# A change to a kernel

A Trainium2 kernel in Tile. Each change is traced through the code before it is run; then its result is given, and at the end why.

## The inputs

The reference program's inputs, by name, type and shape:

~~~text
x: float32 [16, 128, 512]
ctx_1024: float32 [16, 2048, 512]
L0_xattn_wq: float32 [512, 512]
L0_xattn_bq: float32 [512]
L0_xattn_wk: float32 [512, 512]
L0_xattn_bk: float32 [512]
L0_xattn_wv: float32 [512, 512]
L0_xattn_bv: float32 [512]
L0_xattn_wo: float32 [512, 512]
L0_xattn_bo: float32 [512]
L0_attn_in_proj_w: float32 [2048, 512]
L0_attn_conv_w: float32 [1024, 4]
L0_attn_conv_b: float32 [1024]
L0_attn_x_proj_w: float32 [64, 1024]
L0_attn_dt_proj_w: float32 [1024, 32]
L0_attn_dt_proj_b: float32 [1024]
L0_attn_A_log: float32 [1024, 16]
L0_attn_D: float32 [1024]
L0_attn_out_proj_w: float32 [512, 1024]
L0_attn_mlp_w1: float32 [2048, 512]
L0_attn_mlp_b1: float32 [2048]
L0_attn_mlp_w2: float32 [512, 2048]
L0_attn_mlp_b2: float32 [512]
L0_attn_norm1_w: float32 [512]
L0_ffn_cond: float32 [4, 2048, 256]
L0_ffn_mask: float32 [4, 2048]
L0_ffn_W_shared: float32 [512, 512]
L0_ffn_W_expert: float32 [512, 512]
L0_ffn_W_gate: float32 [512, 7]
L0_ffn_bias: float32 [512]
~~~

## The kernel

This version passes the check below. Parts that the changes do not touch are left out, as marked.

~~~python
from contextlib import ExitStack
import concourse.bass as bass
import concourse.tile as tile
from concourse import mybir
from concourse._compat import with_exitstack
from concourse.masks import make_identity
FP = mybir.dt.float32
AF = mybir.ActivationFunctionType
ALU = mybir.AluOpType
AX = mybir.AxisListType
PSUM = bass.MemoryType.PSUM
DRAM = bass.MemoryType.DRAM
P = 128
B, NQ, D, S = 16, 128, 512, 2048
H, HD = 16, 32
KC = D // P
SB = S // 512
DI, DS, DTR = 1024, 16, 32
EC = DI // P
DFF = 2048
FC = DFF // P
GB = 2
GT = GB * NQ
WS = 6
MB = 2
MT = MB * NQ
NE = 7
NH = 4
@with_exitstack
def perceiver_layer(ctx: ExitStack, tc: tile.TileContext, a: dict, out: bass.AP):
    nc = tc.nc
    const = ctx.enter_context(tc.tile_pool(name="const", bufs=1))
    dram = ctx.enter_context(tc.tile_pool(name="dram", bufs=1, space=DRAM))
    ident = const.tile([P, P], FP, tag="ident", name="ident")
    make_identity(nc, ident)
    def const_in(name, shape):
        t = const.tile(shape, FP, tag=name, name=name)
        nc.gpsimd.dma_start(t, a[name])
        return t
    def row_in(pool, name):
        t = pool.tile([P, D], FP, tag=name, name=name)
        nc.gpsimd.dma_start(t, a[name].partition_broadcast(P))
        return t
    x1d = dram.tile([B, NQ, D], FP, tag="x1d", name="x1d")
    zd = [dram.tile([NQ, D], FP, tag=f"zd{b}", name=f"zd{b}") for b in range(B)]
    xnd = [dram.tile([NQ, D], FP, tag=f"xnd{b}", name=f"xnd{b}") for b in range(B)]
    bcd = [dram.tile([2 * DS, GT], FP, tag=f"bcd{g}", name=f"bcd{g}") for g in range(B // GB)]
    mv = const.tile([P, B, 2], FP, tag="mv", name="mv")
    rstd = const.tile([P, B], FP, tag="rstd", name="rstd")
    mvz = const.tile([P, B, 2], FP, tag="mvz", name="mvz")
    def moments(pool, dst, src):
        st = pool.tile([P, 6], FP, tag="st", name="st", bufs=4)
        nc.vector.bn_stats(st, src)
        nc.vector.bn_aggr(dst, st)
    def mean_square(pool, dst, m):
        n = m.shape[1]
        nc.vector.tensor_tensor(dst, m[:, :, 0], m[:, :, 0], ALU.mult)
        nc.vector.tensor_tensor(dst, dst, m[:, :, 1], ALU.add)
    def root_first(pool, src, eps):
        n = src.shape[1]
        v, y, t = (pool.tile([P, MB], FP, tag=k, name=k)[:, 0:n] for k in ("rv", "ry", "rt"))
        nc.vector.tensor_scalar_add(v, src, eps)
        return v, y, t
    def root_second(v, y, t):
        nc.scalar.activation(y, v, AF.Ln)
        nc.scalar.activation(y, y, AF.Exp, scale=-0.5)
    def root_third(dst, v, y, t):
        nc.vector.tensor_tensor(t, y, y, ALU.mult)
        nc.vector.tensor_tensor(t, t, v, ALU.mult)
        nc.vector.tensor_scalar(t, t, -0.5, 1.5, ALU.mult, ALU.add)
        nc.vector.tensor_tensor(dst, y, t, ALU.mult)
    def inv_sqrt(pool, dst, src, eps):
        r = root_first(pool, src, eps)
        root_second(*r)
        root_third(dst, *r)
    NG = B // GB
    NU = B * SB * 4
    LAG = 22
    NF = B // MB
    with ExitStack() as es:
        acon = es.enter_context(tc.tile_pool(name="acon", bufs=1))
        keep = es.enter_context(tc.tile_pool(name="keep", bufs=2))
        ssm = es.enter_context(tc.tile_pool(name="ssm", bufs=2))
        psum = es.enter_context(tc.tile_pool(name="psum", bufs=1, space=PSUM))
        att = es.enter_context(ExitStack())
        pool = att.enter_context(tc.tile_pool(name="att", bufs=2))
        es.enter_context(tc.manual_schedule())
        def acon_in(name, shape, src=None):
            t = acon.tile(shape, FP, tag=name, name=name)
            nc.gpsimd.dma_start(t, a[name] if src is None else src)
            return t
        banks = [psum.tile([P, 512], FP, tag=f"s{j}", name=f"bank{j}") for j in range(4)]
        avp = psum.tile([P, 4, P], FP, tag="av", name="avp")
        hst = [
            psum.tile([P, NH // 2, GT], FP, tag="h0", name="hst0"),
            ssm.tile([P, NH // 2, GT], FP, tag="h1", name="hst1", bufs=1),
        ]
        pa = psum.tile([P, 2, 256], FP, tag="pa", name="pa")
        pc = psum.tile([P, 2, 256], FP, tag="pc", name="pc")
# ... lines 100 to 106 left out
        wfac, cfac, held = {}, {}, {}
        def heads(ps):
            return ps.rearrange("p (k q) -> p k q", q=P)
        def halves(ps):
            return ps.rearrange("p (k q) -> p k q", q=256)
        def load_ctx(g, names=("c00", "c10", "c11", "c01")):
            for n in names:
                j, c = int(n[1]), int(n[2])
                t = pool.tile(
                    [P, 2, 256], FP, tag=n, name=f"{n}_{g}", bufs=1 if n == "c01" else 2
                )
                nc.sync.dma_start(
                    t,
                    a["ctxT"][g // SB, g % SB][
                        :, 2 * j : 2 * j + 2, c * 256 : (c + 1) * 256
                    ],
                )
                ctx_t[g, j, c] = t
        def load_w(i, b):
            for c in range(KC):
                t = ssm.tile([P, KC, P], FP, tag="ws", name=f"wqo{i}_{b}_{c}", bufs=WS)
                if i == 0:
                    nc.sync.dma_start(t, a["wqkvo"][i][:, :, c * P : (c + 1) * P])
                else:
                    nc.sync.dma_start(t.rearrange("p a b -> p (a b)"), a["wqkvo"][i][:, c, :])
                wts_in[i, b, c] = t
        def load_x(b):
            t = keep.tile([P, D], FP, tag="x", name=f"x{b}", bufs=4)
            nc.sync.dma_start(t, a["x"][b])
            xts[b] = t
        def reload_x(b):
            t = keep.tile([P, D], FP, tag="x", name=f"xn{b}", bufs=4)
            nc.sync.dma_start(t, xnd[b])
            xts[b] = t
        def split(u):
            return u // 16, u // 4 % 4, u % 4
        FACTORS = {
# ... lines 144 to 151 left out
        def load_factors(of, i):
            for o, j, name in ((0, 0, "a11"), (0, 1, "a12"), (1, 1, "a22"), (1, 0, "s3")):
                t = pool.tile([P, 2, 256], FP, tag=of + name, name=of + name, bufs=1)
                nc.sync.dma_start(
                    t, a["wqkvo"][i][:, 2 * j : 2 * j + 2, o * 256 : (o + 1) * 256]
                )
                wfac[of, name] = t
        def weight_sums(of):
            a11, a12, a22, s3 = (wfac[of, n] for n in ("a11", "a12", "a22", "s3"))
            for n in ("s1", "s2", "s4"):
                wfac[of, n] = pool.tile([P, 2, 256], FP, tag=of + n, name=of + n, bufs=1)
            s1, s2, s4 = (wfac[of, n] for n in ("s1", "s2", "s4"))
            nc.vector.tensor_tensor(s1, s3, a22, ALU.add)
            nc.vector.tensor_tensor(s2, s1, a11, ALU.subtract)
            nc.vector.tensor_tensor(s3, a11, s3, ALU.subtract)
            nc.vector.tensor_tensor(s4, a12, s2, ALU.subtract)
        def ctx_sums(g, names):
            b11, b12, b21, b22 = (ctx_t[g, j, c] for j in range(2) for c in range(2))
            for n in names:
                t = pool.tile([P, 2, 256], FP, tag=n, name=f"{n}_{g}", bufs=1)
                cfac[g, n] = t
                x, y = {
                    "t1": lambda: (b12, b11),
                    "t2": lambda: (b22, cfac[g, "t1"]),
                    "t3": lambda: (b22, b12),
                    "t4": lambda: (b21, cfac[g, "t2"]),
                }[n]()
                nc.gpsimd.tensor_tensor(t, x, y, ALU.subtract)
        def product(of, g, i, ps):
            w, x = FACTORS[i]
            w, x = wfac[of, w], ctx_t[g, *x] if isinstance(x, tuple) else cfac[g, x]
            l, m = (w, x) if of == "k" else (x, w)
            for r in range(2):
# ... lines 185 to 193 left out
        def k_sum(g, o, c, pc, x):
            for r in range(2):
                hg = 2 * o + r
                if (g, hg) not in kts:
                    kts[g, hg] = pool.tile(
# ... lines 199 to 207 left out
        def v_sum(g, o, c, pc, x):
            t = pool.tile([P, 2, 256], FP, tag=f"v{o}{c}", name=f"v{g}_{o}{c}", bufs=1)
            vts[g, o, c] = t
            if pc is None:
                nc.scalar.copy(t, x)
            else:
                nc.vector.tensor_tensor(t, pc, x, ALU.add)
        sums = {"k": k_sum, "v": v_sum}
        def x_products(of, g, ph, pa, pc):
            for i, ps in (((1, pa), (2, pc)), ((7, pa), (5, pc)))[ph]:
                product(of, g, i, ps)
        def hold(key, g, pa, tag):
            t = pool.tile([P, 2, 256], FP, tag=tag, name=f"{tag}{key}{g}", bufs=1)
            nc.scalar.copy(t, pa)
            held[key] = t
        def x_sums(of, g, ph, pa, pc):
            sums[of](g, ph, ph, pc, held[of])
        def y_products(of, g, ph, pa, pc):
            for i, ps in (((6, pa),), ((3, pc), (4, pa)))[ph]:
                product(of, g, i, ps)
        def y_sums(of, g, ph, pa, pc, tag="u2"):
            if ph == 0:
                hold(of + "u2", g, pa, tag)
            else:
                sums[of](g, 0, 1, pc, held[of + "u2"])
                sums[of](g, 1, 0, None, pa)
        def scores(u):
            b, sb, hg = split(u)
            for j in range(4):
                rows = slice(j * HD, (j + 1) * HD)
                nc.tensor.matmul(
                    banks[j], qts[b][rows, hg, :], kts[u // 4, hg][rows, :], start=True, stop=True
                )
            del kts[u // 4, hg]
        def maxima(u):
            b, sb, hg = split(u)
            for j in range(4):
                nc.vector.tensor_reduce(
                    stats[b][0][j][:, sb, hg : hg + 1], banks[j], AX.X, ALU.max, negate=True
                )
        def exps(u):
            b, sb, hg = split(u)
            nm, sm = stats[b]
            pr = pool.tile([P, 4, 512], FP, tag="pr", name=f"pr{u}", bufs=1)
# ... lines 252 to 261 left out
        def turn(u, i):
            ps = heads(banks[i])
            for j in range(4):
                nc.tensor.transpose(ps[:, j, :], prs[u][:, j, i * P : (i + 1) * P], ident)
            pT = pool.tile([P, 4, P], FP, tag="pT", name="pT", bufs=4)
            if i == 2:
                nc.vector.tensor_copy(pT, ps)
            else:
                nc.scalar.copy(pT, ps)
            pts[u, i] = pT
        def weighted(u):
# ... lines 273 to 287 left out
            if hg == 3:
                t = keep.tile([P, 4, P], FP, tag="avs", name=f"avs{b}_{sb}", bufs=4)
                nc.scalar.copy(t, avp)
                avs[b, sb] = t
        def moments_of(b):
            moments(keep, mv[:, b, :], xts[b])
            xts[b, "r"] = root_first(keep, mv[:, b, 1:2], 1e-5)
        def root_of(b):
            root_second(*xts[b, "r"])
        def normal(b):
            x = xts[b]
            root_third(rstd[:, b : b + 1], *xts.pop((b, "r")))
            xn = keep.tile([P, D], FP, tag="aT", name="xn", bufs=1)
            nc.vector.tensor_scalar(
                xn, x, mv[:, b, 0:1], rstd[:, b : b + 1], ALU.subtract, ALU.mult
            )
            nc.gpsimd.tensor_tensor(x, x, bo, ALU.add)
            xts[b, "n"] = xn
            nm = [keep.tile([P, SB, 4], FP, tag=f"nm{j}", name=f"nm{b}_{j}") for j in range(4)]
            sm = keep.tile([P, SB, H], FP, tag="sm", name=f"sm{b}")
            stats[b] = nm, sm
        def turned(b, ps):
            xn = xts.pop((b, "n"))
            for kc in range(KC):
                nc.tensor.transpose(heads(ps)[:, kc, :], xn[:, kc * P : (kc + 1) * P], ident)
            xnT = keep.tile([P, KC, P], FP, tag="fx", name="xnT")
            nc.vector.tensor_copy(xnT, heads(ps))
            xts[b, "t"] = xnT
        def queries(b, ps):
# ... lines 317 to 327 left out
            qT = pool.tile([P, KC, P], FP, tag="qT", name=f"qT{b}")
# ... lines 329 to 337 left out
        def joined(b):
            parts, sm = stats[b]
            nm = keep.tile([P, SB, H], FP, tag="nm", name=f"nm{b}")
            for j in range(4):
                nc.vector.tensor_copy(
                    nm.rearrange("p s (k j) -> p s k j", j=4)[:, :, :, j], parts[j]
                )
            lo = keep.tile([P, 1, H], FP, tag="lo", name="lo")
            flat = lo.rearrange("p a h -> p (a h)")
            nc.vector.tensor_reduce(flat, nm.rearrange("p s h -> p h s"), AX.X, ALU.min)
            nc.vector.tensor_tensor(nm, lo.to_broadcast([P, SB, H]), nm, ALU.subtract)
            stats[b] = nm, sm, lo, flat
        def shares(b):
            nc.scalar.activation(stats[b][0], stats[b][0], AF.Exp)
        def joined_last(b):
            nm, sm, lo, flat = stats[b]
            stats[b] = nm
            nc.vector.tensor_tensor(sm, sm, nm, ALU.mult)
            nc.vector.tensor_reduce(flat, sm.rearrange("p s h -> p h s"), AX.X, ALU.add)
            nc.vector.reciprocal(lo, lo)
            nc.vector.tensor_tensor(nm, nm, lo.to_broadcast([P, SB, H]), ALU.mult)
        fxs = {}
        def spread_out(b, sb):
            fx = keep.tile([P, H, HD], FP, tag="fx", name="fx")
            nc.gpsimd.tensor_copy(fx, stats[b][:, sb, :].unsqueeze(2).to_broadcast([P, H, HD]))
            fxs[b, sb] = fx.rearrange("p h d -> p (h d)")
        def scaled(b, sb, ps):
            fx = fxs.pop((b, sb))
            for hg in range(4):
                nc.tensor.transpose(heads(ps)[:, hg, :], fx[:, hg * P : (hg + 1) * P], ident)
            t = avs.pop((b, sb))
            if sb == 0:
                aT = keep.tile([P, KC, P], FP, tag="aT", name="aT", bufs=1)
                avs[b] = aT
                nc.vector.tensor_tensor(aT, t, heads(ps), ALU.mult)
            else:
                nc.vector.tensor_tensor(t, t, heads(ps), ALU.mult)
                nc.gpsimd.tensor_tensor(avs[b], avs[b], t, ALU.add)
        def out_proj(aT, b, ps):
            for kc in range(KC):
                wo = wts_in.pop((3, b, kc)).rearrange("p a b -> p (a b)")
                nc.tensor.matmul(ps, aT[:, kc, :], wo, start=(kc == 0), stop=(kc == KC - 1))
        def attended(b, ps):
            aT, x = avs.pop(b), xts[b]
            out_proj(aT, b, ps)
            nc.vector.tensor_tensor(x, x, ps, ALU.add)
            nc.sync.dma_start(x1d[b], x)
            moments_of(b)
# ... lines 386 to 393 left out
        def bt(t):
            return t.rearrange("p (b t) -> p b t", b=GB)
        def load_win(g, i):
            t = ssm.tile([P, KC, P], FP, tag="ws", name=f"win{g}_{i}", bufs=WS)
            nc.sync.dma_start(t, a["win"][i // 4][:, :, (i % 4) * P : (i % 4 + 1) * P])
            wts_in[g, i] = t
        def load_wout(g, i, ec):
            t = ssm.tile([P, KC, P], FP, tag="ws", name=f"wout{g}_{i}_{ec}", bufs=WS)
            nc.sync.dma_start(t.rearrange("p a b -> p (a b)"), a["wout"][:, ec, :])
            wts_in[g, i, ec] = t.rearrange("p a b -> p (a b)")
        def normed(b):
            x = xts[b]
            root_third(rstd[:, b : b + 1], *xts.pop((b, "r")))
            nc.vector.tensor_scalar(
                x, x, mv[:, b, 0:1], rstd[:, b : b + 1], ALU.subtract, ALU.mult
            )
        def z_turned(b, ps):
            g, i = divmod(b, GB)
            if i == 0:
                zTs[g] = ssm.tile([P, KC, GT], FP, tag="zT", name=f"zT{g}", bufs=1)
            for kc in range(KC):
                nc.tensor.transpose(heads(ps)[:, kc, :], xts[b][:, kc * P : (kc + 1) * P], ident)
            nc.sync.dma_start(xnd[b], xts.pop(b))
            nc.scalar.copy(zTs[g][:, :, i * NQ : (i + 1) * NQ], heads(ps))
        def in_proj(g, i, ps):
            w = wts_in.pop((g, i))
            for kc in range(KC):
                nc.tensor.matmul(
                    ps, w[:, kc, :], zTs[g][:, kc, :], start=(kc == 0), stop=(kc == KC - 1)
                )
        def x_part(g, ec, ps):
            ps = ps[:, 0:GT]
            in_proj(g, ec, ps)
            t = ssm.tile([P, GT], FP, tag="xa", name=f"xa{g}_{ec}", bufs=10)
# ... lines 428 to 441 left out
        def z_part(g, ec, ps):
            ps = ps[:, 0:GT]
            in_proj(g, EC + ec, ps)
            t = ssm.tile([P, GT], FP, tag="zs", name=f"zs{g}_{ec}", bufs=16)
            nc.scalar.copy(t, ps)
            zss[g, ec] = t
        def silu_first(g, ec, ts):
            v = ts[g, ec]
            t = ssm.tile([P, GT], FP, tag="sg", name="sg", bufs=5)
            nc.scalar.activation(t, v, AF.Abs)
            nc.scalar.activation(t, t, AF.Exp, scale=-1.0)
            nc.scalar.activation(t, t, AF.Ln, bias=1.0)
            sgs.append((v, t))
        def silu_second():
            for v, t in sgs:
                nc.vector.scalar_tensor_tensor(t, v, 0.0, t, ALU.min, ALU.subtract)
        def silu_third():
            for v, t in sgs:
                nc.scalar.activation(t, t, AF.Exp)
                nc.gpsimd.tensor_tensor(v, v, t, ALU.mult)
            sgs.clear()
        def x_proj(g, ps):
            ps = ps[0 : DTR + 2 * DS, 0:GT]
            for ec in range(EC):
                nc.tensor.matmul(
                    ps, xproj[:, ec, :], xas[g, ec], start=(ec == 0), stop=(ec == EC - 1)
                )
            xd = ssm.tile([DTR + 2 * DS, GT], FP, tag="xd", name=f"xd{g}", bufs=1)
            nc.vector.tensor_copy(xd, ps)
            nc.sync.dma_start(bcd[g], xd[DTR:, :])
            xds[g] = xd
        def load_bc(t, base):
            if 0 <= t < 32 * NG:
                g, q = t // 32, t % 4
                x = ssm.tile([P, NH, GT], FP, tag=f"bc{base}", name=f"bc{t}_{base}")
                rows = bcd[g][base + q * NH : base + (q + 1) * NH, :]
                nc.sync.dma_start(
                    x.rearrange("p n t -> p (n t)"),
                    rows.rearrange("n t -> (n t)").partition_broadcast(P),
                )
                bcs[t, base] = x
        def load_dtproj(g, ec):
            t = ssm.tile([DTR, P], FP, tag="dtw", name=f"dtw{g}_{ec}", bufs=1)
            nc.sync.dma_start(t, a["dtproj"][:, ec * P : (ec + 1) * P])
            dts[g, ec] = t
        def dt_first(g, ec, ps):
            ps = ps[:, 0:GT]
            nc.tensor.matmul(
                ps, dts[g, ec], xds[g][0:DTR, :], start=True, stop=True
            )
            e = ssm.tile([P, GT], FP, tag="e", name="e", bufs=1)
            nc.scalar.activation(e, ps, AF.Abs, bias=dtb[:, ec : ec + 1])
            nc.scalar.activation(e, e, AF.Exp, scale=-1.0)
            dt = ssm.tile([P, GT], FP, tag="dt", name="dt")
            nc.vector.tensor_scalar(dt, ps, dtb[:, ec : ec + 1], 0.0, ALU.add, ALU.max)
            u = ssm.tile([P, GT], FP, tag="u", name="u", bufs=1)
            nc.gpsimd.tensor_scalar(u, e, 1.0, 1.0, ALU.mult, ALU.add)
            dts[g, ec] = dt, e, u
        def dt_second(g, ec):
            dt, e, u = dts[g, ec]
            nc.vector.scalar_tensor_tensor(e, u, 1.0, e, ALU.subtract, ALU.subtract)
            l = ssm.tile([P, GT], FP, tag="l", name="l", bufs=1)
            nc.scalar.activation(l, u, AF.Ln)
            dts[g, ec] = dt, e, l
        def dt_third(g, ec):
            dt, e, u = dts[g, ec]
            nc.gpsimd.tensor_tensor(dt, dt, e, ALU.subtract)
            nc.gpsimd.tensor_tensor(dt, dt, u, ALU.add)
            dx = ssm.tile([P, GT], FP, tag="dx", name="dx")
            nc.gpsimd.tensor_tensor(dx, dt, xas[g, ec], ALU.mult)
            dts[g, ec] = dt, dx
        def inputs(g, r):
# ... lines 514 to 516 left out
            for i in range(2):
                w = ssm.tile([P, NH // 2, GT], FP, tag="w", name=f"w{i}", bufs=4)
                nc.gpsimd.tensor_tensor(
                    w,
                    dx.unsqueeze(1).to_broadcast([P, NH // 2, GT]),
                    bcs[g * 32 + r, 0][:, i * NH // 2 : (i + 1) * NH // 2, :],
                    ALU.mult,
                )
                wts[g, r].append(w)
        def anew(i):
            nc.vector.memset(hst[i].rearrange("p n (b t) -> p (n b) t", b=GB)[:, :, 0:1], 0.0)
        def decays(g, r, i):
            ec, q = divmod(r, 4)
            dt = dts[g, ec][0]
            for k in range(NH // 2):
                n = q * NH + i * NH // 2 + k
                nc.scalar.activation(
                    bt(hst[i][:, k, :])[:, :, 1:],
                    bt(dt)[:, :, 1:],
                    AF.Exp,
                    scale=aneg[:, ec, n : n + 1],
                )
            if q == 0 and i == 1:
                x = xas[g, ec]
                nc.scalar.activation(x, x, AF.Copy, scale=dskip[:, ec : ec + 1])
        def scan(g, r, i):
            ec, q = divmod(r, 4)
            w = wts[g, r][i]
            flat = w.rearrange("p n t -> p (n t)")
            nc.vector.tensor_tensor_scan(
                flat, hst[i].rearrange("p n t -> p (n t)"), flat, 0.0, ALU.mult, ALU.add
            )
            nc.vector.tensor_tensor(
# ... lines 550 to 553 left out
            elif (q, i) == (0, 1):
                s = ssm.tile([P, 2, GT], FP, tag="ysum", name="ysum", bufs=1)
                nc.gpsimd.tensor_tensor(s, ysum[g, ec], w, ALU.add)
                ysum[g, ec] = s
            else:
                s = ysum[g, ec]
                nc.gpsimd.tensor_tensor(s, s, w, ALU.add)
# ... lines 561 to 566 left out
        def projected(g, i, ps):
            b = g * GB + i
            x = xts.pop(b)
            for ec in range(EC):
                nc.tensor.matmul(
                    ps,
                    zss[g, ec][:, i * NQ : (i + 1) * NQ],
                    wts_in.pop((g, i, ec)),
                    start=(ec == 0),
                    stop=(ec == EC - 1),
                )
                if ec + WS < EC:
                    load_wout(g, i, ec + WS)
            nc.vector.tensor_tensor(x, x, ps, ALU.add)
            moments(keep, mvz[:, b, :], x)
            if b // MB == NF - 1:
                xrs[b] = x
            else:
                nc.sync.dma_start(zd[b], x)
            done.add(b)
        fpool, fcs, xrs, hss, mTs, fTs, accs, stage, done = [], {}, {}, {}, {}, {}, {}, {}, set()
        wfs, turn_of = {}, [0]
        def open_ffn():
            p = es.enter_context(tc.tile_pool(name="ffn", bufs=1))
            fpool.append(p)
            def put_in(name, src, shape):
                t = p.tile(shape, FP, tag=name, name=name)
                nc.sync.dma_start(t, src)
                fcs[name] = t
            turned_pair(0)
            load_wf(0, 1, 0)
            put_in("b1", a["b1"], [P, FC])
            load_wf(0, 1, 1)
        def load_rows():
            for name in ("b2", "fbias"):
                fcs[name] = fpool[0].tile([P, D], FP, tag=name, name=name)
                nc.sync.dma_start(fcs[name], a[name].partition_broadcast(P))
            for name, n in (("wg", NE), ("wsh", D)):
                fcs[name] = fpool[0].tile([P, KC, n], FP, tag=name, name=name)
                nc.sync.dma_start(fcs[name], a[name])
        def load_wex():
            fcs["wex"] = fpool[0].tile([P, KC, D], FP, tag="wex", name="wex")
            nc.sync.dma_start(fcs["wex"], a["wex"])
        def flat(ps):
            return ps.rearrange("p k q -> p (k q)")
        def bank():
            t = (banks[0], banks[1], flat(avp), flat(pa))[turn_of[0] % 4]
            turn_of[0] += 1
            return t
        def seqs(m):
            return [(i, m * MB + i) for i in range(MB)]
        def load_wf(m, k, q):
            for i in range(2):
                t = fpool[0].tile([P, 1024], FP, tag="wf", name=f"wf{m}_{k}_{q}_{i}", bufs=6)
                if k == 1:
                    t = t.rearrange("p (a b) -> p a b", b=256)
                    nc.sync.dma_start(t, a["w1"][q][:, :, i * 256 : (i + 1) * 256])
                else:
                    t = t.rearrange("p (a b) -> p a b", b=512)
                    nc.sync.dma_start(t, a["w2"][:, q * 4 + i * 2 : q * 4 + i * 2 + 2, :])
                wfs[m, k, q, i] = t
        def load_normw():
            fcs["normw"] = acon.tile([P, D], FP, tag="bo", name="normw")
            nc.sync.dma_start(fcs["normw"], a["normw"].partition_broadcast(P))
        def load_z(m):
            for i, b in seqs(m):
                assert b in done
                if m:
                    xrs[b] = fpool[0].tile([P, D], FP, tag="xr", name=f"xr{b}", bufs=4)
                else:
                    xrs[b] = keep.tile([P, D], FP, tag="x", name=f"xr{b}", bufs=4)
                nc.sync.dma_start(xrs[b], zd[b])
        def load_x1(m):
            for i, b in seqs(m):
                stage[b, "x1"] = fpool[0].tile([P, D], FP, tag="x1", name=f"x1_{b}", bufs=2)
                nc.sync.dma_start(stage[b, "x1"], x1d[b])
        def small(name, shape):
            return keep.tile(shape, FP, tag=name, name=name, bufs=2)
        def z_norm(m):
            ms, r = small("ms", [P, MB]), small("rz", [P, MB])
            mean_square(keep, ms, mvz[:, m * MB : (m + 1) * MB, :])
            inv_sqrt(keep, r, ms, 1e-6)
            for i, b in seqs(m):
                nc.vector.scalar_tensor_tensor(
                    xrs[b], xrs[b], r[:, i : i + 1], fcs["normw"], ALU.mult, ALU.mult
                )
        def turned_in(src, b, key, ps=None):
            ps = bank() if ps is None else ps
            for kc in range(KC):
                nc.tensor.transpose(heads(ps)[:, kc, :], src[:, kc * P : (kc + 1) * P], ident)
            stage[b, key] = ps
        def x_turned(m, ii):
            for i in ii:
                b = m * MB + i
                turned_in(stage.pop((b, "xf")), b, "fT")
            for i in ii:
                b = m * MB + i
                fTs[b] = fpool[0].tile([P, KC, NQ], FP, tag=f"fT{i}", name=f"fT{b}")
                nc.vector.tensor_copy(fTs[b], heads(stage.pop((b, "fT"))))
        def turned_pair(m):
            t = fpool[0].tile([P, KC, MT], FP, tag="mT", name=f"mT{m}")
            mTs[m] = t
            for i, b in seqs(m):
                copy = nc.vector.tensor_copy if i else nc.scalar.copy
                copy(t[:, :, i * NQ : (i + 1) * NQ], heads(stage.pop((b, "mT"))))
        def hidden(m, q):
            if q == 0:
                turn_of[0] += 2
            ps = [bank(), bank()]
            for j in range(4):
                w = wfs[m, 1, q, j // 2]
                for kc in range(KC):
                    nc.tensor.matmul(
                        ps[j // 2][:, j % 2 * MT : (j % 2 + 1) * MT],
                        w[:, kc, j % 2 * P : (j % 2 + 1) * P],
                        mTs[m][:, kc, :],
                        start=(kc == 0),
                        stop=(kc == KC - 1),
                    )
            stage[m, q] = ps
        def gelus(m, q):
            ps = stage.pop((m, q))
            t = fpool[0].tile([P, 4, MT], FP, tag="hs", name=f"hs{m}_{q}", bufs=4)
            for j in range(4):
# ... lines 691 to 699 left out
        def second(m, q):
            if q == 0:
                accs[m] = [bank(), bank()]
            order = [(j, i) for j in range(4) for i in range(MB)]
            if q == 3:
                order.sort(key=lambda ji: ji[1])
            for j, i in order:
                nc.tensor.matmul(
                    accs[m][i],
                    hss[m, q][:, j, i * NQ : (i + 1) * NQ],
                    wfs[m, 2, q, j // 2][:, j % 2, :],
                    start=(q == 0 and j == 0),
                    stop=(q == 3 and j == 3),
                )
        def with_b2(m):
            for i, b in seqs(m):
                nc.gpsimd.tensor_tensor(xrs[b], xrs[b], fcs["b2"], ALU.add)
        def mlp_sum(m, ii):
            n = len(ii)
            mv2, r, ms = small("mv2", [P, n, 2]), small("r2", [P, n]), small("ms", [P, n])
            for j, i in enumerate(ii):
                x = xrs[m * MB + i]
                nc.vector.tensor_tensor(x, x, accs[m][i], ALU.add)
                moments(keep, mv2[:, j, :], x)
            mean_square(keep, ms, mv2)
            inv_sqrt(keep, r, ms, 1e-6)
            stage[m, *ii, "r2"] = r
        def mlp_norm(m, ii):
            n, r = len(ii), stage.pop((m, *ii, "r2"))
            mv3, r3 = small("mv3", [P, n, 2]), small("r3", [P, n])
            for j, i in enumerate(ii):
                b = m * MB + i
                x = xrs[b]
                nc.vector.scalar_tensor_tensor(
                    x, x, r[:, j : j + 1], fcs["normw"], ALU.mult, ALU.mult
                )
                nc.vector.tensor_tensor(x, x, stage.pop((b, "x1")), ALU.add)
                moments(keep, mv3[:, j, :], x)
            inv_sqrt(keep, r3, mv3[:, :, 1], 1e-5)
            stage[m, *ii, "r3"] = mv3, r3
        def flat_tile(name):
            return fpool[0].tile([P, D], FP, tag="xf", name=name, bufs=4)
        def last_norm(m, ii):
            mv3, r3 = stage.pop((m, *ii, "r3"))
            for j, i in enumerate(ii):
                b = m * MB + i
                xf = flat_tile(f"xf{b}")
                nc.vector.tensor_scalar(
                    xf, xrs[b], mv3[:, j, 0:1], r3[:, j : j + 1], ALU.subtract, ALU.mult
                )
                nc.gpsimd.tensor_tensor(xrs[b], xrs[b], fcs["fbias"], ALU.add)
                stage[b, "xf"] = xf
        def gate(m, ii):
            n = len(ii)
            ps = bank()[:, 0 : n * 8].rearrange("p (i e) -> p i e", e=8)[:, :, 0:NE]
            for j, i in enumerate(ii):
                for kc in range(KC):
                    nc.tensor.matmul(
                        ps[:, j, :],
                        fTs[m * MB + i][:, kc, :],
                        fcs["wg"][:, kc, :],
                        start=(kc == 0),
                        stop=(kc == KC - 1),
                    )
            stage[m, *ii, "g"] = ps
        def gated(m, ii):
            n, pg = len(ii), stage.pop((m, *ii, "g"))
            gm, gs = small("gm", [P, n, 1]), small("gs", [P, n, 1])
            sc, top = small("sc", [P, n, 8]), small("top", [P, n, 8])
            nc.vector.tensor_reduce(gm, pg, AX.X, ALU.max)
            nc.vector.memset(sc, 0.0)
# ... lines 771 to 786 left out
            nc.vector.tensor_tensor(gs, top[:, :, 0:1], top[:, :, 1:2], ALU.add)
            for j, i in enumerate(ii):
                stage[m * MB + i, "gs"] = gs[:, j, :]
        def experts(m, i):
            b = m * MB + i
            ps = [bank(), bank()]
            for t, w in zip(ps, (fcs["wex"], fcs["wsh"])):
                for kc in range(KC):
# ... lines 795 to 800 left out
                    )
            stage[b, "e"] = ps
        def result(m, i):
            b = m * MB + i
            pe, psh = stage.pop((b, "e"))
            r = flat_tile(f"res{b}")
            nc.vector.scalar_tensor_tensor(
                r, pe, stage.pop((b, "gs")), xrs[b], ALU.mult, ALU.add
            )
            nc.vector.tensor_tensor(r, r, psh, ALU.add)
            nc.sync.dma_start(out[b], r)
        units = []
        def unit(loads=(), pe=(), post=()):
            units.append(([*loads], [*pe], [*post], []))
        def call(f, *xs):
            return lambda: f(*xs)
        def turn_unit(m, loads):
            unit(
                loads,
                [call(z_norm, m)] + [lambda i=i, b=b: turned_in(xrs[b], b, "mT") for i, b in seqs(m)],
                [call(turned_pair, m)],
            )
        both = tuple(range(MB))
        def hidden_units(m):
            for q in range(4):
                unit([call(load_wf, m, 1, q)], [call(hidden, m, q)], [call(gelus, m, q)])
            if m:
                units[-4][2].append(call(mlp_norm, m - 1, both))
                units[-3][2].append(call(last_norm, m - 1, both))
                units[-1][1].insert(0, call(x_turned, m - 1, both))
        def expert_units(m):
            for i in range(MB):
                unit((), [call(experts, m, i)], [call(result, m, i)])
            units[-2][1].insert(0, call(gate, m, both))
            units[-2][2].insert(0, call(gated, m, both))
        def second_units(m):
            for q in range(4):
                unit([call(load_wf, m, 2, q)], [call(second, m, q)])
            units[-4][3].append(call(load_x1, m))
            units[-2][2].append(call(with_b2, m))
            if m < NF - 1:
                units[-1][2].append(call(mlp_sum, m, both))
        def feed(k):
            for f in (units[k + 2][0] if k + 2 < len(units) else ()):
                f()
            for f in (units[k + 1][3] if k + 1 < len(units) else ()):
                f()
            if k:
                for f in units[k - 1][2]:
                    f()
            if k < len(units):
                for f in units[k][1]:
                    f()
        for m in range(NF - 1):
            hidden_units(m)
            if m:
                expert_units(m - 1)
            second_units(m)
            if m < NF - 2:
                units[-4][3].append(call(load_z, m + 1))
                units[-3][2].append(call(z_norm, m + 1))
                units[-2][1].extend(
                    lambda i=i, b=b: turned_in(xrs[b], b, "mT") for i, b in seqs(m + 1)
                )
                units[-2][2].append(call(turned_pair, m + 1))
        units[0][0].clear()
        units[1][0].clear()
        feeds = len(units) - 1
        m = NF - 1
        units[-1][1].append(call(z_norm, m))
        turn_unit(m, ())
        units[-1][1].pop(0)
        hidden_units(m)
        expert_units(m - 1)
        second_units(m)
        for i in both:
            units[-1][1].extend(call(f, m, (i,)) for f in (mlp_sum, mlp_norm, last_norm))
        for i in both:
            units[-1][1].extend([call(x_turned, m, (i,)), call(gate, m, (i,))])
            units[-1][1].extend([call(experts, m, i), call(gated, m, (i,)), call(result, m, i)])
        late, after, inner, middle, loads = ({} for _ in range(5))
        def put(where, u, f):
            where.setdefault(u, []).append(f)
        for b in range(B):
            s = 16 * b
            if b:
                put(loads, s - 8, lambda b=b: load_x(b))
                put(loads, s - 5, lambda b=b: load_w(0, b))
                put(inner, s - 7, lambda b=b: moments_of(b))
                put(middle, s - 6, lambda b=b: root_of(b))
                put(inner, s - 6, lambda b=b: normal(b))
                put(late, s - 5, lambda ps, b=b: turned(b, ps))
                put(late, s - 4, lambda ps, b=b: queries(b, ps))
            e = s + 16
            put(loads, e + 5, lambda b=b: load_w(3, b))
            put(inner, e, lambda b=b: joined(b))
            put(middle, e + 1, lambda b=b: shares(b))
            put(inner, e + 1, lambda b=b: joined_last(b))
            for sb in range(SB):
                put(inner, e + 2 + sb // 2, lambda b=b, sb=sb: spread_out(b, sb))
                put(late, e + 3 + sb // 2, lambda ps, b=b, sb=sb: scaled(b, sb, ps))
            put(late, e + 6, lambda ps, b=b: attended(b, ps))
            put(middle, e + 7, lambda b=b: root_of(b))
            put(inner, e + 7, lambda b=b: normed(b))
            put(late, e + 8, lambda ps, b=b: z_turned(b, ps))
        for g in range(NG):
            p = 32 * (g + 1)
            for ec in range(EC):
                put(loads, p + 8 + ec, lambda g=g, ec=ec: load_win(g, ec))
                put(loads, p + 8 + ec, lambda g=g, ec=ec: load_win(g, EC + ec))
                put(late, p + 9 + ec, lambda ps, g=g, ec=ec: x_part(g, ec, ps))
                put(late, p + 9 + ec, lambda ps, g=g, ec=ec: z_part(g, ec, ps))
# ... lines 913 to 916 left out
            for ec in range(EC):
                put(loads, s - 4 + 4 * ec, lambda g=g, ec=ec: load_dtproj(g, ec))
                put(late, s - 3 + 4 * ec, lambda ps, g=g, ec=ec: dt_first(g, ec, ps))
                put(middle, s - 2 + 4 * ec, lambda g=g, ec=ec: dt_second(g, ec))
                put(inner, s - 2 + 4 * ec, lambda g=g, ec=ec: dt_third(g, ec))
            for i in range(GB):
                for ec in range(WS):
                    put(loads, s + 32 + 2 * i, lambda g=g, i=i, ec=ec: load_wout(g, i, ec))
                put(loads, s + 31 + 2 * i, lambda b=g * GB + i: reload_x(b))
                put(late, s + 33 + 2 * i, lambda ps, g=g, i=i: projected(g, i, ps))
        put(loads, NU - 20, load_normw)
        put(loads, NU - 5, lambda: load_z(0))
        put(inner, NU - 3, lambda: z_norm(0))
        for i, b in seqs(0):
            put(late, NU - 1, lambda ps, b=b: turned_in(xrs[b], b, "mT", ps))
        load_x(0)
        load_factors("k", 1)
        load_ctx(0)
        load_factors("v", 2)
# ... lines 936 to 939 left out
        bvx = keep.tile([P, KC, P], FP, tag="fx", name="bvx")
# ... lines 941 to 943 left out
        weight_sums("v")
        ways = (("k", pa, pc, "u2"), ("v", halves(banks[0]), halves(banks[1]), "u2v"))
        for ph in range(2):
            for of, sa, sc, tag in ways:
# ... lines 948 to 950 left out
            for of, sa, sc, tag in ways:
                y_products(of, 0, ph, sa, sc)
                y_sums(of, 0, ph, sa, sc, tag)
        ps = banks[2]
        out_proj(bvx, -1, ps)
        nc.vector.tensor_tensor(bo, bo, ps, ALU.add)
# ... lines 957 to 960 left out
        normal(0)
        turned(0, banks[3])
        queries(0, banks[2])
        anew(0)
        anew(1)
        last = 32 * NG + LAG + 32 + 4
        fed = 0
        for u in range(last):
            live = u < NU
            g, r = divmod(u - 32 - LAG, 32)
            scans = 0 <= g < NG
            made, phase = divmod(u + 3, 4)
            makes = 0 < made < B * SB
            of, phase = ("k", "v")[phase // 2], phase % 2
            load_bc(u + 2 - 32 - LAG, 0)
            if u % 4 == 1 and made + 1 < B * SB:
                load_ctx(made + 1, ("c00", "c10", "c11"))
            if u % 4 == 2 and made + 1 < B * SB:
                load_ctx(made + 1, ("c01",))
            for f in loads.get(u, ()):
                f()
            if scans:
                decays(g, r, 0)
            if u > NU:
                while fed < feeds * (u - NU) // (last - 1 - NU):
                    feed(fed)
                    fed += 1
            load_bc(u + 1 - 32 - LAG, DS)
            if u == NU + 1:
                load_rows()
            if live:
                scores(u)
            if 1 <= u <= NU:
                weighted(u - 1)
            if u == NU:
                att.close()
                open_ffn()
            if u == NU + 8:
                load_wex()
            if live:
                maxima(u)
            if makes:
                x_products(of, made, phase, pa, pc)
            if live:
                exps(u)
            if makes and u % 4 == 1:
# ... lines 1007 to 1014 left out
            if makes:
                hold(of, made, pa, "u1")
            if scans:
                decays(g, r, 1)
            if makes:
                x_sums(of, made, phase, pa, pc)
            if live:
                for i in range(4):
                    turn(u, i)
            if scans:
                scan(g, r, 1)
            for f in middle.get(u, ()):
                f()
            for i, f in enumerate(late.get(u, ())):
                f(banks[i % 4 if live else 2 + i % 2])
            for f in after.get(u, ()):
                f()
            for f in inner.get(u, ()):
                f()
            if makes:
                y_products(of, made, phase, pa, pc)
                y_sums(of, made, phase, pa, pc)
            silu_second()
        while fed < len(units):
            feed(fed)
            fed += 1
        feed(fed)
def _layout(x, ctx_1024, **w):
    import numpy as np
    def rows(m):
        return m.reshape(-1, P, m.shape[1]).transpose(1, 0, 2)
    def chan(v):
        return v.reshape(-1, P).T
    def quarters(m):
        return np.stack([rows(m[:, i * 512 : (i + 1) * 512]) for i in range(4)])
    xa = {k[len("L0_xattn_") :]: v for k, v in w.items() if k.startswith("L0_xattn_")}
    sm = {k[len("L0_attn_") :]: v for k, v in w.items() if k.startswith("L0_attn_")}
    ff = {k[len("L0_ffn_") :]: v for k, v in w.items() if k.startswith("L0_ffn_")}
    arrays = {
        "x": x,
# ... lines 1055 to 1080 left out
def kernel(**inputs):
# ... lines 1082 to 1087 left out
    for name, arr in laid.items():
        arrays[f"in_{name}_dram"] = arr
        args[name] = nc.dram_tensor(
            f"in_{name}_dram", arr.shape, mybir.dt.from_np(arr.dtype), kind="ExternalInput"
        ).ap()
    out = nc.dram_tensor("out_0_dram", (B, NQ, D), FP, kind="ExternalOutput").ap()
# ... lines 1094 to 1098 left out
~~~

## The check

Each version is built for the chip and then run in the instruction-level simulator with its race detector on. The run must end, and the outputs must be finite and agree with the reference within bounds. A version can fail by a data race, a semaphore race, a deadlock, NaN or inf, wrong values, a read of memory that it has not written, or a refusal by the build. The simulator fills memory that was never written with NaN and refuses most reads of bytes that still belong to an earlier tile. Tile gives a tile its slot at its first write; tiles of one tag take their slots in the order in which the code first writes them, while other ready work may be reordered; a deadlock over slots is found when the kernel is built.

## Change 1, to the kernel above

~~~diff
--- before.py
+++ after.py
@@ -58,7 +58,9 @@
         nc.vector.tensor_tensor(dst, dst, m[:, :, 1], ALU.add)
     def root_first(pool, src, eps):
         n = src.shape[1]
-        v, y, t = (pool.tile([P, MB], FP, tag=k, name=k)[:, 0:n] for k in ("rv", "ry", "rt"))
+        v, y, t = (
+            pool.tile([P, MB], FP, tag=k, name=k, bufs=4)[:, 0:n] for k in ("rv", "ry", "rt")
+        )
         nc.vector.tensor_scalar_add(v, src, eps)
         return v, y, t
     def root_second(v, y, t):
@@ -447,7 +449,7 @@
             zss[g, ec] = t
         def silu_first(g, ec, ts):
             v = ts[g, ec]
-            t = ssm.tile([P, GT], FP, tag="sg", name="sg", bufs=5)
+            t = ssm.tile([P, GT], FP, tag="sg", name="sg", bufs=4)
             nc.scalar.activation(t, v, AF.Abs)
             nc.scalar.activation(t, t, AF.Exp, scale=-1.0)
             nc.scalar.activation(t, t, AF.Ln, bias=1.0)
@@ -585,7 +587,7 @@
                 nc.sync.dma_start(zd[b], x)
             done.add(b)
         fpool, fcs, xrs, hss, mTs, fTs, accs, stage, done = [], {}, {}, {}, {}, {}, {}, {}, set()
-        wfs, turn_of = {}, [0]
+        wfs, turn_of = {}, [2]
         def open_ffn():
             p = es.enter_context(tc.tile_pool(name="ffn", bufs=1))
             fpool.append(p)
@@ -610,7 +612,7 @@
         def flat(ps):
             return ps.rearrange("p k q -> p (k q)")
         def bank():
-            t = (banks[0], banks[1], flat(avp), flat(pa))[turn_of[0] % 4]
+            t = (*banks[:3], flat(avp), flat(pa), flat(pc))[turn_of[0] % 6]
             turn_of[0] += 1
             return t
         def seqs(m):
@@ -642,14 +644,20 @@
                 nc.sync.dma_start(stage[b, "x1"], x1d[b])
         def small(name, shape):
             return keep.tile(shape, FP, tag=name, name=name, bufs=2)
+        def z_first(m):
+            assert all(b in done for i, b in seqs(m))
+            ms = small("ms", [P, MB])
+            mean_square(keep, ms, mvz[:, m * MB : (m + 1) * MB, :])
+            stage[m, "z"] = root_first(keep, ms, 1e-6)
         def z_norm(m):
-            ms, r = small("ms", [P, MB]), small("rz", [P, MB])
-            mean_square(keep, ms, mvz[:, m * MB : (m + 1) * MB, :])
-            inv_sqrt(keep, r, ms, 1e-6)
+            r = small("rz", [P, MB])
+            root_third(r, *stage.pop((m, "z")))
             for i, b in seqs(m):
                 nc.vector.scalar_tensor_tensor(
                     xrs[b], xrs[b], r[:, i : i + 1], fcs["normw"], ALU.mult, ALU.mult
                 )
+        def root(*key):
+            root_second(*stage[key])
         def turned_in(src, b, key, ps=None):
             ps = bank() if ps is None else ps
             for kc in range(KC):
@@ -670,8 +678,6 @@
                 copy = nc.vector.tensor_copy if i else nc.scalar.copy
                 copy(t[:, :, i * NQ : (i + 1) * NQ], heads(stage.pop((b, "mT"))))
         def hidden(m, q):
-            if q == 0:
-                turn_of[0] += 2
             ps = [bank(), bank()]
             for j in range(4):
                 w = wfs[m, 1, q, j // 2]
@@ -716,17 +722,17 @@
                 nc.gpsimd.tensor_tensor(xrs[b], xrs[b], fcs["b2"], ALU.add)
         def mlp_sum(m, ii):
             n = len(ii)
-            mv2, r, ms = small("mv2", [P, n, 2]), small("r2", [P, n]), small("ms", [P, n])
+            mv2, ms = small("mv2", [P, n, 2]), small("ms", [P, n])
             for j, i in enumerate(ii):
                 x = xrs[m * MB + i]
                 nc.vector.tensor_tensor(x, x, accs[m][i], ALU.add)
                 moments(keep, mv2[:, j, :], x)
             mean_square(keep, ms, mv2)
-            inv_sqrt(keep, r, ms, 1e-6)
-            stage[m, *ii, "r2"] = r
+            stage[m, *ii, "r2"] = root_first(keep, ms, 1e-6)
         def mlp_norm(m, ii):
-            n, r = len(ii), stage.pop((m, *ii, "r2"))
-            mv3, r3 = small("mv3", [P, n, 2]), small("r3", [P, n])
+            n = len(ii)
+            mv3, r = small("mv3", [P, n, 2]), small("r2", [P, n])
+            root_third(r, *stage.pop((m, *ii, "r2")))
             for j, i in enumerate(ii):
                 b = m * MB + i
                 x = xrs[b]
@@ -735,12 +741,13 @@
                 )
                 nc.vector.tensor_tensor(x, x, stage.pop((b, "x1")), ALU.add)
                 moments(keep, mv3[:, j, :], x)
-            inv_sqrt(keep, r3, mv3[:, :, 1], 1e-5)
-            stage[m, *ii, "r3"] = mv3, r3
+            stage[m, *ii, "mv3"] = mv3
+            stage[m, *ii, "r3"] = root_first(keep, mv3[:, :, 1], 1e-5)
         def flat_tile(name):
             return fpool[0].tile([P, D], FP, tag="xf", name=name, bufs=4)
         def last_norm(m, ii):
-            mv3, r3 = stage.pop((m, *ii, "r3"))
+            mv3, r3 = stage.pop((m, *ii, "mv3")), small("r3", [P, len(ii)])
+            root_third(r3, *stage.pop((m, *ii, "r3")))
             for j, i in enumerate(ii):
                 b = m * MB + i
                 xf = flat_tile(f"xf{b}")
@@ -814,19 +821,14 @@
             units.append(([*loads], [*pe], [*post], []))
         def call(f, *xs):
             return lambda: f(*xs)
-        def turn_unit(m, loads):
-            unit(
-                loads,
-                [call(z_norm, m)] + [lambda i=i, b=b: turned_in(xrs[b], b, "mT") for i, b in seqs(m)],
-                [call(turned_pair, m)],
-            )
         both = tuple(range(MB))
         def hidden_units(m):
             for q in range(4):
                 unit([call(load_wf, m, 1, q)], [call(hidden, m, q)], [call(gelus, m, q)])
             if m:
-                units[-4][2].append(call(mlp_norm, m - 1, both))
-                units[-3][2].append(call(last_norm, m - 1, both))
+                for j, key, f in ((-4, "r2", mlp_norm), (-3, "r3", last_norm)):
+                    units[j][2].insert(0, call(root, m - 1, *both, key))
+                    units[j][2].append(call(f, m - 1, both))
                 units[-1][1].insert(0, call(x_turned, m - 1, both))
         def expert_units(m):
             for i in range(MB):
@@ -851,33 +853,38 @@
             if k < len(units):
                 for f in units[k][1]:
                     f()
-        for m in range(NF - 1):
+        for m in range(NF):
             hidden_units(m)
             if m:
                 expert_units(m - 1)
             second_units(m)
-            if m < NF - 2:
-                units[-4][3].append(call(load_z, m + 1))
-                units[-3][2].append(call(z_norm, m + 1))
+            if m < NF - 1:
+                if m < NF - 2:
+                    units[-5][2].append(call(load_z, m + 1))
+                units[-4][2].append(call(z_first, m + 1))
+                units[-3][2].extend([call(root, m + 1, "z"), call(z_norm, m + 1)])
                 units[-2][1].extend(
                     lambda i=i, b=b: turned_in(xrs[b], b, "mT") for i, b in seqs(m + 1)
                 )
                 units[-2][2].append(call(turned_pair, m + 1))
         units[0][0].clear()
         units[1][0].clear()
-        feeds = len(units) - 1
         m = NF - 1
-        units[-1][1].append(call(z_norm, m))
-        turn_unit(m, ())
-        units[-1][1].pop(0)
-        hidden_units(m)
-        expert_units(m - 1)
-        second_units(m)
         for i in both:
-            units[-1][1].extend(call(f, m, (i,)) for f in (mlp_sum, mlp_norm, last_norm))
+            units[-1][1].extend(
+                call(f, m, *x)
+                for f, x in (
+                    (mlp_sum, [(i,)]),
+                    (root, [i, "r2"]),
+                    (mlp_norm, [(i,)]),
+                    (root, [i, "r3"]),
+                    (last_norm, [(i,)]),
+                )
+            )
         for i in both:
             units[-1][1].extend([call(x_turned, m, (i,)), call(gate, m, (i,))])
             units[-1][1].extend([call(experts, m, i), call(gated, m, (i,)), call(result, m, i)])
+        feeds = 56
         late, after, inner, middle, loads = ({} for _ in range(5))
         def put(where, u, f):
             where.setdefault(u, []).append(f)
@@ -926,6 +933,8 @@
                 put(late, s + 33 + 2 * i, lambda ps, g=g, i=i: projected(g, i, ps))
         put(loads, NU - 20, load_normw)
         put(loads, NU - 5, lambda: load_z(0))
+        put(inner, NU - 4, lambda: z_first(0))
+        put(middle, NU - 3, lambda: root(0, "z"))
         put(inner, NU - 3, lambda: z_norm(0))
         for i, b in seqs(0):
             put(late, NU - 1, lambda ps, b=b: turned_in(xrs[b], b, "mT", ps))
@@ -977,7 +986,7 @@
                 load_ctx(made + 1, ("c00", "c10", "c11"))
             if u % 4 == 2 and made + 1 < B * SB:
                 load_ctx(made + 1, ("c01",))
-            for f in loads.get(u, ()):
+            for f in loads.get(u, ()) if u <= NU else ():
                 f()
             if scans:
                 decays(g, r, 0)
@@ -985,6 +994,8 @@
                 while fed < feeds * (u - NU) // (last - 1 - NU):
                     feed(fed)
                     fed += 1
+            for f in loads.get(u, ()) if u > NU else ():
+                f()
             load_bc(u + 1 - 32 - LAG, DS)
             if u == NU + 1:
                 load_rows()
@@ -1026,7 +1037,7 @@
             for f in middle.get(u, ()):
                 f()
             for i, f in enumerate(late.get(u, ())):
-                f(banks[i % 4 if live else 2 + i % 2])
+                f(banks[i % 4 if live else 3])
             for f in after.get(u, ()):
                 f()
             for f in inner.get(u, ()):
~~~

### Trace

1. Hunks in order.
- `root_first`: tags rv, ry, rt go from 2 to 4 slots.
- `silu_first`: tag sg goes from 5 to 4 slots.
- `turn_of` starts at 2.
- `bank()` rotates over six: 0 `banks[0]`, 1 `banks[1]`, 2 `banks[2]`, 3 `avp`, 4 `pa`, 5 `pc`.
- `z_norm` is split into `z_first`, `root`, `z_norm`.
- `hidden` loses `turn_of[0] += 2`.
- `mlp_sum`, `mlp_norm`, `last_norm`: the inverse root is spread over three calls through `stage`.
- `turn_unit` is removed and `root` calls enter `hidden_units`.
- The unit loop covers all NF; `load_z`, `z_first`, `z_norm` move; `feeds = 56`.
- `z_first(0)` and `root(0, "z")` are scheduled at NU-4 and NU-3.
- For u > NU, `loads` run after `feed`.
- `late` uses `banks[3]` alone once attention ends.

2. Unit numbers. m=0 has units 0..7. For m≥1, base = 8+10(m-1), with H0..H3, E0, E1, S0..S3 at base..base+9. The total is 78. `feed(k)` issues post(k-1) before pe(k), so every bank filled in pe(k) and read in post(k) is read before pe(k+1) writes.

3. Handover of the first "mT". At u=255 `late` holds one `dt_first` entry ahead of the two `turned_in` calls, indexed `i % 4`, as before. They are read by `turned_pair(0)` in `open_ffn` at u=256, ahead of any `bank()` call. The first `feed` comes at u=258, where `56*2//57` = 1.

4. Bank rotation, m=0. H0 takes 2,3; H1 4,5; H0's successors H2 0,1 and H3 2,3. S0 sets `accs[0]` = 4,5. In S2, `turned_in` for m=1 takes 0,1, and the counter stands at 14, which is 2 mod 6. Is `accs` overwritten while open? Only S2 calls `bank()` between S0 and `mlp_sum`, which sits in post(S3) and is issued before pe(H0 of m=1). It takes the two banks after `accs`, so `accs` survives.

5. Rotation, m=1. H0 2,3; H1 4,5; H2 0,1. H3 runs `x_turned` on 2,3, copies them out inside the same function, then `hidden` on 4,5. E0: `gate` 0, `experts` 1,2. E1: 3,4. S0: `accs` 5,0. S2: 1,2, copied out in post(S2). Outside the last unit, no pe phase needs more than four banks, and none holds a bank across units except `accs`. Later m shift by 19 mod 6 = 1 and keep the pattern. Every tile is 512 fp32 columns, one bank, and the Trainium skill's PSUM page allows one bank per matmul output. `flat(pc)` has the same shape as `flat(pa)`.

6. Last unit, m=7. `accs[7]` = a, a+1, and S2 has no `turned_in` since `m < NF - 1` fails. The first `for i in both` loop issues both `mlp_sum` calls before any `bank()`. Then i=0 takes `x_turned` a+2, `gate` a+3, `experts` a+4, a+5, and i=1 takes a, a+1, a+2, a+3. Each was read earlier in program order: `accs` by `mlp_sum`, a+2 by the fT copy, a+3 by `gated` for i=0. No overlap.

7. `pa`, `pc`, `avp` after attention. `makes` needs `made < 64`, so u ≤ 252; `weighted(255)` runs at u=256. All precede u=258. `late` on `banks[3]` is outside the rotation, and the printed `late` functions that run on it after attention read `ps` before returning. Several in one step now serialise on one bank through Tile's WAR edges.

8. `done` assertions. Lines 913 to 916, which set `s`, are left out; `divmod(u - 32 - LAG, 32)` gives s = 32g+54. So `projected(g, i)` runs at 32g+87+2i: g=5 at 247, 249; g=6 at 279, 281; g=7 at 311, 313, with `last` = 314. `load_z(m+1)` is post of E1, issued in `feed(base+6)`, and for m=0 in `feed(4)`.
- `load_z(5)`: base 38, `feed(44)`; g=5 is long done.
- `load_z(6)`: base 48, `feed(54)` needs `56*(u-256)//57 ≥ 55`, so u=312, after 281.
- `z_first(7)`: base 58, `feed(65)`, in the final `while`, after u=313.
- `z_first(0)` at u=252 follows g=0 at 89.
All hold.

9. xr slots (4). At `load_z(m+1)`, pair m-1 has just been freed: `result(m-1, 1)` precedes `load_z` in the same post list because `expert_units` filled it first. Pair m holds 2 slots and pair m+1 takes 2. For m=0, `units[-5]` is H3, and pair 0 lives in tag x, so xr is empty. Pair 7 stays in tag x via `xrs[b] = x`.

10. Tag x (4 slots). Pair 0 is taken at u=251 and freed by `result(0, ·)` in `feed(13)` and `feed(14)`, at u=271 and 272. Meanwhile x15 lives until `z_turned(15)` at 264, and x14 until 248: three live. `reload_x(12)` comes at 277, with all four slots free. x12 and x13 go to `zd` by 281; x14 and x15 come at 309, 311. No shortage arises.

11. rv, ry, rt (4 slots). A triple lives from `root_first` to `root_third`. r2(m): post S3 to post H0. r3(m): post H0 to post H1. z(m+1): post S0 to post S1. These hardly overlap. `attended(15)` at 262 holds one triple until `normed` at 263. At u=252..253 z(0) is alone, since b=14 finished at 247. At most two or three are live. Order in post H0 is `root`, `gelus`, `mlp_norm`, so y is written by Ln and Exp before `root_third` reads it. Keys match: `call(root, m - 1, *both, key)` gives `(m-1, 0, 1, "r2")`, and `(root, [i, "r2"])` gives `(m, i, "r2")`. At u=253 `middle` runs before `inner`, so `root(0, "z")` precedes `z_norm(0)`.

12. Small tags (2 slots). `ms` is read by `root_first` at once. `r2` and `r3` are written and used in one function. `mv3` lives from `mlp_norm` to `last_norm`, one at a time. `mv3[:, :, 1]` is a strided SBUF read on VectorE, the same operand as before.

13. sg slots. A tile is written in `silu_first`, read in `silu_second` at the end of the step, and freed by `silu_third`. If five were written before a `silu_third`, the build would deadlock. The calls are scheduled in lines 913 to 916 and 1007 to 1014, left out. The printed schedule yields one `x_part` and one `z_part` per step, which suggests about two tiles per step, but the count cannot be formed from the printed lines. The suspicion stays open.

14. Moved loads. For u > NU the `loads` entries now follow `feed` on the sync queue. `load_win` at p+8+ec, `load_dtproj`, `load_wout` and `reload_x` still precede their `late` consumers of later steps. A load waiting on a ws slot waits for consumers issued in earlier steps, so no cycle forms. wf: `feed(k)` writes unit k+2's pair while k and k+1 hold four, six in all, and pe(k-1) was issued earlier.

15. Space. Six more slots of [P, 2] fp32 add at most 192 bytes per partition after padding; one sg slot of 1 KiB goes. SBUF use falls.

16. Forecast. No printed line shows a fault. The riskiest new access is the six-bank rotation against the open `accs` group, closed by `mlp_sum` in `units[-1][2]` being issued before the next pe and by S2 taking only two banks. The open risk is a slot deadlock on sg at 4, decided by unseen lines. The version is expected to pass.

Verdict before the run: it passes the check (chance of passing: 77 in 100).

### Result

The version passed the check.

## Why change 1 passed

A near version deadlocked:

~~~text
DeadlockException: Deadlock detected!
Tile xr7_31422 (needed by I-31423, InstDMACopy from kernel.py::640) is waiting for a slot of tag 'xr' of pool 'ffn' (bufs=4); all of that tag's slots are held by xr3_30004, xr4_30746, xr5_30748, xr6_31420.
If the tiles on a line above must be live at the same time, raise bufs= for their tag or give some of them another tag.
  line 1105, in kernel: with tile.TileContext(nc) as tc:
~~~

From that version to this one:

~~~diff
--- before.py
+++ after.py
@@ -861,5 +861,5 @@
             if m < NF - 1:
                 if m < NF - 2:
-                    units[-4][3].append(call(load_z, m + 1))
+                    units[-5][2].append(call(load_z, m + 1))
                 units[-4][2].append(call(z_first, m + 1))
                 units[-3][2].extend([call(root, m + 1, "z"), call(z_norm, m + 1)])
~~~

The tightest place is tag `xr` with `bufs=4`: for m=2 to m=6, pairs m-1 and m fill it until `result` reads `xrs[b]`. The line `units[-5][2].append(call(load_z, m + 1))` keeps it right. For m ≥ 1 it appends the load to the post list of the last expert unit, behind `result(m - 1, 1)`, so both old tiles have had their last read issued before the new pair is written.

The near version used `units[-4][3]`, which `feed` issues before both `result` calls. For m=2 that is `feed(23)` at u=281, with xr2 to xr5 live. `result(1, 0)` frees xr2 for xr6; xr7 waits for xr3, as the message shows, and xr3 is freed only in `feed(24)` at u=282.

The message does not name the rest of the cycle. Likely it is `projected(6, 1)`, also at u=281: its `load_wout(g, i, ec + WS)` loads queue on sync behind xr7, and its VectorE add precedes `result(1, 1)`.

The original kernel has the same line, but `feeds` was 67, which put `feed(23)` at u=277 and `feed(24)` at u=278, with no `projected` between them.

The rule comes from the slot wait in the message and the likely cycle in the code: a slot wait must not hold back, on its queue, work on which the slot's release depends. The near version gave no program; this version on a chip: not run.

The trace in hindsight. Step 9 decided it: it placed `load_z` behind `result(m-1, 1)` in the same post list and counted two slots for pair m and two for pair m+1. Step 16 ranked the six-bank rotation as the riskiest access, while the near version's run points at the `xr` slots. The pass settles the doubt of step 13: `sg` at 4 slots gave no deadlock at build. Step 13 rested on left-out lines and a guess of two tiles per step. Steps 3, 8 and 10 rested on s = 32g+54, inferred because the line that sets `s` is left out.

To carry over. When a change alters the pacing of a hand-ordered schedule (here `feeds`), recheck each load into a full pool tag: either the last reader of the slot is issued before the load, or neither that reader nor anything it depends on or queues behind may need a later DMA on the same queue.
